# A change to a kernel

A Trainium2 kernel in Tile. Each change is traced through the code before it is run; then its result is given, and at the end why.

## The inputs

The reference program's inputs, by name, type and shape:

~~~text
x: float32 [6250, 128]
src: int32 [100000]
dst: int32 [100000]
edge_attr_16: float32 [100000, 16]
L0_gnn_Wk: float32 [128, 128]
L0_gnn_bk: float32 [128]
L0_gnn_Wq: float32 [128, 128]
L0_gnn_bq: float32 [128]
L0_gnn_Wv: float32 [128, 128]
L0_gnn_bv: float32 [128]
L0_gnn_Wa: float32 [128, 128]
L0_gnn_ba: float32 [128]
L0_gnn_rel_att: float32 [8, 16, 16]
L0_gnn_rel_msg: float32 [8, 16, 16]
L0_gnn_rel_pri: float32 [8]
L0_gnn_skip: float32 [1]
L1_gnn_We: float32 [16, 128]
L1_gnn_be: float32 [128]
L1_gnn_W1: float32 [4, 128, 128]
L1_gnn_b1: float32 [4, 128]
L1_gnn_W2: float32 [4, 128, 128]
L1_gnn_b2: float32 [4, 128]
L1_gnn_gamma: float32 [4, 128]
L1_gnn_beta: float32 [4, 128]
L2_gnn_W1: float32 [128, 128]
L2_gnn_b1: float32 [128]
L2_gnn_W2: float32 [128, 128]
L2_gnn_b2: float32 [128]
L3_gnn_W: float32 [128, 128]
L3_gnn_W_self: float32 [128, 128]
~~~

## The kernel

This version passes the check below. Parts that the changes do not touch are left out, as marked.

~~~python
from contextlib import ExitStack
import concourse.bass as bass
import concourse.tile as tile
from concourse import mybir
from concourse.masks import make_identity
from concourse._compat import with_exitstack
F32 = mybir.dt.float32
I32 = mybir.dt.int32
AF = mybir.ActivationFunctionType
ALU = mybir.AluOpType
AX = mybir.AxisListType
PSUM = bass.MemoryType.PSUM
DRAM = bass.MemoryType.DRAM
P = 128
N = 6250
E = 100000
D = 128
NB = 49
NFULL = N // P
NTAIL = N - NFULL * P
H = 8
DK = D // H
EC = 16
LAYERS = 4
LN_EPS = 1e-5
BIG = 1e30
G = 2
GS = G * P
GSHIFT = GS.bit_length() - 1
Q = 4
NT = -(-((E + NB * (GS - 1)) // GS * G) // 8) * 8
NG = NT // G
NO = NT // 8
PE_, EPP = 125, E // 125
# ... lines 35 to 41 stand in the diff
    ident = const.tile([P, P], F32)
    make_identity(nc, ident)
    col = const.tile([P, P], F32)
    nc.gpsimd.iota(col, pattern=[[1, P]], base=0, channel_multiplier=0,
                   allow_small_or_imprecise_dtypes=True)
    ones = const.tile([P, 1], F32)
    nc.vector.memset(ones, 1.0)
    def row_bcast(v, name, n):
        t = const.tile([P, n], F32, name=name)
        nc.sync.dma_start(t, bass.AP(tensor=v.tensor, offset=v.offset, ap=[[0, P], [1, n]]))
        return t
    x_sb = const.tile([P, NB, D], F32)
    h_sb = const.tile([P, NB, D], F32)
    src_sb = const.tile([P, NT], I32)
    lo_sb = const.tile([P, NT], F32)
    gblk = const.tile([1, NG], I32)
    deg = const.tile([P, NB], F32)
    stats = const.tile([P, NB, 2], F32)
    rstd = const.tile([P, NB, 1], F32)
    nc.vector.memset(x_sb[:, NFULL, :], 0.0)
    nc.sync.dma_start(x_sb[:, :NFULL, :],
                      a["x"][:NFULL * P, :].rearrange("(b p) f -> p b f", p=P))
    nc.sync.dma_start(x_sb[:NTAIL, NFULL, :], a["x"][NFULL * P:, :])
    rec_d = dram.tile([NT * P, RW], I32, name="rec_d")
    rec_view = rec_d.rearrange("(p t) w -> p t w", t=NT)
    def table(name):
        return dram.tile([NB * P, D], F32, name=name)
    def table_rows(t, c0, c1):
        return t[c0 * P:c1 * P, :].rearrange("(b p) f -> p b f", p=P)
    CHUNKS = [(c, min(c + 4, NB)) for c in range(0, NB, 4)]
    def sort_edges():
        with tc.tile_pool(name="sort", bufs=1) as sp, tc.tile_pool(name="sortw", bufs=3) as sw, \
                tc.tile_pool(name="sortp", bufs=1, space=PSUM) as pp:
            CH = 110
            pad = sp.tile([P, CH, RW], I32)
            nc.vector.memset(pad, 0)
            nc.vector.memset(pad[:, :, 1:2].bitcast(F32), -1.0)
            for c in range(0, NT, CH):
                nc.sync.dma_start(rec_view[:, c:c + CH, :], pad[:, :min(CH, NT - c), :])
            dst_i = sp.tile([PE_, EPP], I32)
            nc.sync.dma_start(dst_i, a["dst"].rearrange("(p j) -> p j", j=EPP))
            src_i = sp.tile([PE_, EPP], I32)
            nc.sync.dma_start(src_i, a["src"].rearrange("(p j) -> p j", j=EPP))
            rec = sp.tile([PE_, EPP, RW], I32)
            ea = a["edge_attr_16"].rearrange("(p j) w -> p j w", j=EPP)
            EH = EPP // 8
            for c in range(0, EPP, EH):
                part = sw.tile([PE_, EH, EC], F32, name="ea_part", bufs=2)
                nc.sync.dma_start(part, ea[:, c:c + EH, :])
                nc.scalar.copy(rec[:, c:c + EH, 2:].bitcast(F32), part)
            tmp_i = sp.tile([PE_, EPP], I32)
# ... lines 93 to 95 left out
            hi_i = sp.tile([PE_, EPP], I32)
            nc.vector.tensor_scalar(hi_i, dst_i, 7, None, op0=ALU.logical_shift_right)
            hi = sp.tile([PE_, EPP], F32)
            nc.vector.tensor_copy(hi, hi_i)
            cnt = sp.tile([PE_, NB], F32)
            for b in range(NB):
                m = sw.tile([PE_, EPP], F32, name="m")
                nc.vector.tensor_scalar(m, hi, float(b), None, op0=ALU.is_equal)
                nc.vector.tensor_reduce(cnt[:, b:b + 1], m, AX.X, ALU.add)
            rowi = sp.tile([P, 1], F32)
            nc.gpsimd.iota(rowi, pattern=[[0, 1]], base=0, channel_multiplier=1,
                           allow_small_or_imprecise_dtypes=True)
            before = sp.tile([P, P], F32)
            nc.vector.tensor_scalar(before, col, rowi, None, op0=ALU.is_gt)
            upto = sp.tile([P, P], F32)
            nc.vector.tensor_scalar(upto, col, rowi, None, op0=ALU.is_ge)
# ... lines 112 to 122 left out
            end = sp.tile([NB, 1], F32)
            nc.vector.tensor_copy(end, end_p)
            gi = sp.tile([NB, NG], F32)
            nc.gpsimd.iota(gi, pattern=[[1, NG]], base=0, channel_multiplier=0,
                           allow_small_or_imprecise_dtypes=True)
# ... lines 128 to 162 left out
        with tc.tile_pool(name="slots", bufs=2) as sp:
# ... lines 164 to 170 left out
    def inverse_roots(eps):
        nc.vector.tensor_scalar(rstd, stats[:, :, 1:2], eps, None, op0=ALU.add)
        nc.scalar.activation(rstd, rstd, AF.Sqrt)
        nc.vector.reciprocal(rstd, rstd)
    def block_stats(pool, src, b):
        st = pool.tile([P, 6], F32, name="bnst")
        nc.vector.bn_stats(st, src)
        nc.vector.bn_aggr(stats[:, b, :], st)
    def normalized(dst, src, b):
        nc.vector.tensor_scalar(dst, src, stats[:, b, 0:1], rstd[:, b, :],
                                op0=ALU.subtract, op1=ALU.mult)
    def ln_relu(pool, tab=None):
        for b in range(NB):
            block_stats(pool, x_sb[:, b, :], b)
        inverse_roots(LN_EPS)
        for c0, c1 in CHUNKS:
            for b in range(c0, c1):
                normalized(h_sb[:, b, :], x_sb[:, b, :], b)
            nc.scalar.activation(h_sb[:, c0:c1, :], h_sb[:, c0:c1, :], AF.Relu)
            if tab is not None:
                nc.sync.dma_start(table_rows(tab, c0, c1), h_sb[:, c0:c1, :])
    def transposed(pool, psum, src, c0, c1):
        pt = psum.tile([P, 4, P], F32, name="pt")
        for b in range(c0, c1):
            nc.tensor.transpose(pt[:, b - c0, :], src[:, b, :D], ident)
        t = pool.tile([P, 4, P], F32, name="hT")
        nc.scalar.copy(t[:, :c1 - c0, :], pt[:, :c1 - c0, :])
        return t
    def onehot(pool, t0):
        oh = pool.tile([P, Q, P], F32, name="oh")
        nc.vector.tensor_tensor(oh, col[:, None, :].to_broadcast([P, Q, P]),
                                lo_sb[:, t0:t0 + Q, None].to_broadcast([P, Q, P]), ALU.is_equal)
        return oh
    def gather(pool, tab, t0):
        xg = pool.tile([P, Q, D], F32, name="xg")
        for j in range(Q):
            nc.gpsimd.indirect_dma_start(
                out=xg[:, j, :], out_offset=None, in_=tab,
                in_offset=bass.IndirectOffsetOnAxis(ap=src_sb[:, t0 + j:t0 + j + 1], axis=0))
        return xg
    users = {}
    def block_of(engine, g):
        load = lambda: engine.value_load(gblk[0:1, g:g + 1], min_val=0, max_val=NB - 1)
        before = users.setdefault(engine.engine, [])
# ... lines 215 to 221 left out
        ps = psum.tile([P, Q // G, w], F32, name="agg")
# ... lines 223 to 232 left out
    def layer0():
        pre = "L0_gnn_"
        k_tab, v_tab = table("k_tab"), table("v_tab")
        with tc.tile_pool(name="l0", bufs=1) as lp:
# ... lines 237 to 243 left out
            with tc.tile_pool(name="l0q", bufs=1) as qp:
                q_sb = qp.tile([P, NB, D], F32)
                sc = qp.tile([P, NT, H], F32)
                with tc.tile_pool(name="l0w", bufs=1) as wp, \
                        tc.tile_pool(name="l0d", bufs=3) as dp, \
# ... lines 249 to 271 left out
                        pt = pp.tile([P, 4, P], F32, name="pt")
# ... lines 273 to 275 left out
                        pw = pp.tile([P, 3, D], F32, name="pq")
# ... lines 277 to 295 left out
                            pq = pp.tile([P, 3, D], F32, name="pq")
# ... lines 297 to 303 left out
                with tc.tile_pool(name="pa", bufs=3) as ep, \
                        tc.tile_pool(name="pam", bufs=2) as mp, \
# ... lines 306 to 309 left out
                        po = pp.tile([P, Q, P], F32, name="po")
                        for j in range(Q):
                            nc.tensor.transpose(po[:, j, :], oh[:, j, :], ident)
                        ohT = ep.tile([P, Q, P], F32, name="ohT")
# ... lines 314 to 316 left out
                        pq = pp.tile([P, Q, D], F32, name="pq")
# ... lines 318 to 324 left out
                        prod = ep.tile([P, Q, D], F32, name="prod")
# ... lines 326 to 353 left out
                        po = pp.tile([P, Q, P], F32, name="po")
                        for j in range(Q):
                            nc.tensor.transpose(po[:, j, :], oh[:, j, :], ident)
                        ohT = ep.tile([P, Q, P], F32, name="ohT")
# ... lines 358 to 368 left out
                        wv = ep.tile([P, Q, CW], F32, name="wv")
# ... lines 370 to 378 left out
            with tc.tile_pool(name="l0e", bufs=3) as dp, \
# ... lines 380 to 389 left out
                    po = pp.tile([P, 4, D], F32, name="po")
# ... lines 391 to 402 left out
    accp = ctx.enter_context(tc.tile_pool(name="accp", bufs=1))
    acc = accp.tile([P, NB, D], F32)
    def layer1():
        pre = "L1_gnn_"
        with tc.tile_pool(name="l1", bufs=1) as lp:
# ... lines 408 to 423 left out
            with tc.tile_pool(name="l1r", bufs=2) as rp, \
# ... lines 425 to 432 left out
                    pt = pp.tile([P, 4, P], F32, name="pt")
# ... lines 434 to 438 left out
            for l in range(LAYERS):
# ... lines 440 to 451 left out
                        ev = ep.tile([P, Q, D], F32, name="ev")
# ... lines 453 to 461 left out
                with tc.tile_pool(name="l1n", bufs=3) as dp, \
                        tc.tile_pool(name="l1np", bufs=2, space=PSUM) as pp:
                    for c0, c1 in CHUNKS:
                        n = c1 - c0
                        hT = transposed(dp, pp, acc, c0, c1)
                        p1 = pp.tile([P, 4, P], F32, name="p1")
# ... lines 468 to 470 left out
                        nc.scalar.activation(s[:, :n, :], p1[:, :n, :], AF.Silu,
                                             bias=b1[:, l:l + 1])
                        p2 = pp.tile([P, 4, D], F32, name="p2")
# ... lines 474 to 483 left out
                    for c0, c1 in CHUNKS:
# ... lines 485 to 487 left out
                        hc = h_sb[:, c0:c1, :]
# ... lines 489 to 497 left out
    layer1()
    def plain_pass(tab, name):
        with tc.tile_pool(name=name, bufs=3) as ep, \
                tc.tile_pool(name=name + "p", bufs=2, space=PSUM) as pp:
            for t0 in range(0, NT, Q):
                xg = gather(ep, tab, t0)
                oh = onehot(ep, t0)
                segment_add(pp, acc, t0, oh, xg, D)
    def layer2():
        pre = "L2_gnn_"
        with tc.tile_pool(name="l2", bufs=1) as lp:
            dinv = lp.tile([P, NB, 1], F32)
            nc.vector.tensor_scalar(dinv[:, :, 0], deg, 1.0, None, op0=ALU.add)
            nc.scalar.activation(dinv, dinv, AF.Sqrt)
            nc.vector.reciprocal(dinv, dinv)
            for l in (1, 2):
                w = lp.tile([P, D], F32, name=f"w{l}")
                nc.sync.dma_start(w, a[pre + f"W{l}"])
                bias = row_bcast(a[pre + f"b{l}"], f"l2b{l}", D)
                tab = table(f"l2_tab{l}")
                with tc.tile_pool(name=f"l2d{l}", bufs=3) as dp, \
                        tc.tile_pool(name=f"l2dp{l}", bufs=2, space=PSUM) as pp:
                    if l == 1:
                        ln_relu(dp)
                    for c0, c1 in CHUNKS:
                        hT = transposed(dp, pp, h_sb, c0, c1)
                        ph = pp.tile([P, 4, D], F32, name="ph")
                        for b in range(c0, c1):
                            nc.tensor.matmul(ph[:, b - c0, :], hT[:, b - c0, :], w,
                                             start=True, stop=True)
                        n = c1 - c0
                        nc.vector.tensor_tensor(acc[:, c0:c1, :], ph[:, :n, :],
                                                dinv[:, c0:c1, :].to_broadcast([P, n, D]),
                                                ALU.mult)
                        nc.sync.dma_start(table_rows(tab, c0, c1), acc[:, c0:c1, :])
                plain_pass(tab, f"l2e{l}")
                for c0, c1 in CHUNKS:
                    n = c1 - c0
                    hc = h_sb[:, c0:c1, :]
                    nc.vector.tensor_tensor(hc, acc[:, c0:c1, :],
                                            dinv[:, c0:c1, :].to_broadcast([P, n, D]), ALU.mult)
                    nc.vector.tensor_tensor(hc, hc, bias[:, None, :].to_broadcast([P, n, D]),
                                            ALU.add)
                    nc.scalar.activation(hc, hc, AF.Relu)
                    if l == 2:
                        nc.vector.tensor_tensor(x_sb[:, c0:c1, :], x_sb[:, c0:c1, :], hc, ALU.add)
    layer2()
    def layer3():
        pre = "L3_gnn_"
        with tc.tile_pool(name="l3", bufs=1) as lp:
            w = lp.tile([P, 2, D], F32)
            nc.sync.dma_start(w[:, 0, :], a[pre + "W"])
            nc.sync.dma_start(w[:, 1, :], a[pre + "W_self"])
            tab = table("l3_tab")
            with tc.tile_pool(name="l3d", bufs=3) as dp, \
                    tc.tile_pool(name="l3dp", bufs=2, space=PSUM) as pp:
                ln_relu(dp)
                for c0, c1 in CHUNKS:
                    n = c1 - c0
                    hT = transposed(dp, pp, h_sb, c0, c1)
                    ts = dp.tile([P, 4, D], F32, name="ts")
                    for b in range(c0, c1):
                        ph = pp.tile([P, 2, D], F32, name="ph")
                        nc.tensor.matmul(ph, hT[:, b - c0, :], w, start=True, stop=True)
                        nc.scalar.copy(ts[:, b - c0, :], ph[:, 0, :])
                        nc.vector.tensor_tensor(acc[:, b, :], ph[:, 1, :], x_sb[:, b, :], ALU.add)
                    nc.sync.dma_start(table_rows(tab, c0, c1), ts[:, :n, :])
            plain_pass(tab, "l3e")
            nc.sync.dma_start(out[:NFULL * P, :].rearrange("(b p) f -> p b f", p=P),
# ... lines 567 to 572 stand in the diff
                               "rel_msg", "rel_pri", "skip")]
    + ["L1_gnn_" + n for n in ("We", "be", "W1", "b1", "W2", "b2", "gamma", "beta")]
    + ["L2_gnn_" + n for n in ("W1", "b1", "W2", "b2")]
    + ["L3_gnn_" + n for n in ("W", "W_self")]
)
def kernel(**inputs):
    import numpy as _np
    import concourse.bacc as _bacc
    from concourse.bass_utils import run_bass_kernel_spmd as _run
    nc = _bacc.Bacc("TRN2", target_bir_lowering=False, num_devices=1)
    arrays, args = {}, {}
    for name in _INS:
        v = _np.ascontiguousarray(inputs[name])
        arrays[f"in_{name}"] = v
        args[name] = nc.dram_tensor(f"in_{name}", v.shape, mybir.dt.from_np(v.dtype),
                                    kind="ExternalInput").ap()
    out = nc.dram_tensor("out", (N, D), F32, kind="ExternalOutput").ap()
    with tile.TileContext(nc) as tc:
        gnn_stack(tc, args, out)
    r = _run(nc, [arrays], core_ids=[0])
    return r.results[0]["out"]
~~~

## The check

Each version is built for the chip and then run in the instruction-level simulator with its race detector on. The run must end, and the outputs must be finite and agree with the reference within bounds. A version can fail by a data race, a semaphore race, a deadlock, NaN or inf, wrong values, a read of memory that it has not written, or a refusal by the build. The simulator fills memory that was never written with NaN and refuses most reads of bytes that still belong to an earlier tile. Tile gives a tile its slot at its first write; tiles of one tag take their slots in the order in which the code first writes them, while other ready work may be reordered; a deadlock over slots is found when the kernel is built. The race detector takes semaphore waits and drains, with what follows from them, as order. Queue order serves between TensorE's matmuls and transposes, except in the row-tile case below; on another engine it does not order a compute instruction's write after an earlier compute instruction's read, whatever the distance. It also counts as data races, when nothing orders them, two engines on one PSUM bank and 32-partition quadrant, reads included; two matmuls from different row tiles of one tiling mode into one bank and quadrant; and two Pool instructions in which different Q7 cores both read or both write the same 16 partitions, the cores being counted from each operand's start partition. A wait on an engine's compute instruction covers its earlier compute instructions. Most reads of SBUF or PSUM bytes last written under another tensor's name are refused, padding included.

## Change 1, to the kernel above

~~~diff
--- before.py
+++ after.py
@@ -35,7 +35,7 @@
 RW = 2 + EC
 CW = D + H + 1
 @with_exitstack
-def gnn_stack(ctx: ExitStack, tc: tile.TileContext, a: dict, out: bass.AP):
+def general(ctx: ExitStack, tc: tile.TileContext, a: dict, out: bass.AP):
     nc = tc.nc
     const = ctx.enter_context(tc.tile_pool(name="const", bufs=1))
     dram = ctx.enter_context(tc.tile_pool(name="dram", bufs=1, space=DRAM))
@@ -567,6 +567,631 @@
                               acc[:, :NFULL, :])
             nc.sync.dma_start(out[NFULL * P:, :], acc[:NTAIL, NFULL, :])
     layer3()
+T = 784
+G4 = 4
+NG4 = T // G4
+GE = G4 * P
+EP = T * P
+NN = NB * P
+WMAX = NN - P
+PB = 16
+PN = PB * P
+PARTS = 4
+PT = T // PARTS
+CT = 14
+CW2 = CT * P
+CPP = PT // CT
+OFF = CW2 + 1
+K2 = 12
+DPAD = OFF + EP + CW2 + 2
+def node_rows(ap, b0, b1):
+    if b1 <= PB:
+        return ap[:PN, :].rearrange("(l b) f -> l b f", b=PB)[:, b0:b1, :]
+    return ap[b0 * P:b1 * P, :].rearrange("(b l) f -> l b f", l=P)
+def flag_irregular(tc, a, pool):
+    nc = tc.nc
+    dst = a["dst"]
+    R, C = 125, E // 125
+    d = pool.tile([R, C + 1], I32, name="fl_d")
+    nc.vector.memset(d[:, C:], N)
+    nc.sync.dma_start(d[:, :C], dst.rearrange("(p j) -> p j", j=C))
+    nc.scalar.dma_start(d[:R - 1, C:], dst[C:].rearrange("(p j) -> p j", j=C)[:, 0:1])
+    g = pool.tile([1, NG4, 2], I32, name="fl_g")
+    full = E // GE
+    for i, e in enumerate((0, GE - 1)):
+        nc.sync.dma_start(g[:, :full, i],
+                          dst[:full * GE].rearrange("(o g e) -> o g e", o=1, e=GE)[:, :, e])
+    nc.vector.tensor_copy(g[:, full, 0:1], g[:, full - 1, 1:2])
+    nc.scalar.dma_start(g[:, full, 0:1], dst[full * GE:full * GE + 1].rearrange("(o e) -> o e", o=1))
+    nc.scalar.dma_start(g[:, full, 1:2], dst[E - 1:E].rearrange("(o e) -> o e", o=1))
+    nch = T // CT
+    c = pool.tile([1, nch, 2], I32, name="fl_c")
+    for i, e in enumerate((0, CW2 - 1)):
+        nc.scalar.dma_start(c[:, :nch - 1, i],
+                            dst[:(nch - 1) * CW2].rearrange("(o g e) -> o g e", o=1, e=CW2)[:, :, e])
+    nc.sync.dma_start(c[:, nch - 1, 0:1], dst[(nch - 1) * CW2:(nch - 1) * CW2 + 1].rearrange("(o e) -> o e", o=1))
+    nc.sync.dma_start(c[:, nch - 1, 1:2], dst[E - 1:E].rearrange("(o e) -> o e", o=1))
+    bad = pool.tile([R, C], F32, name="fl_bad")
+    nc.vector.tensor_tensor(bad, d[:, :C], d[:, 1:], ALU.is_gt)
+    cnt = pool.tile([P, 3], F32, name="fl_cnt")
+    nc.vector.memset(cnt, 0.0)
+    nc.vector.tensor_reduce(cnt[:R, 0:1], bad, AX.X, ALU.max)
+    gs = pool.tile([1, NG4], F32, name="fl_gs")
+    nc.vector.tensor_tensor(gs, g[:, :, 1], g[:, :, 0], ALU.subtract)
+    nc.vector.tensor_scalar(gs, gs, float(P - 1), None, op0=ALU.is_gt)
+    nc.vector.tensor_reduce(cnt[0:1, 1:2], gs, AX.X, ALU.max)
+    cs = pool.tile([1, nch], F32, name="fl_cs")
+    nc.vector.tensor_tensor(cs, c[:, :, 1], c[:, :, 0], ALU.is_equal)
+    nc.vector.tensor_reduce(cnt[0:1, 2:3], cs, AX.X, ALU.max)
+    one = pool.tile([P, 1], F32, name="fl_one")
+    nc.vector.memset(one, 1.0)
+    tot = pool.tile([1, 1], F32, name="fl_tot")
+    flag = pool.tile([1, 1], I32, name="fl")
+    with tc.tile_pool(name="flp", bufs=1, space=PSUM) as pp:
+        ps = pp.tile([1, 3], F32, name="fl_ps")
+        nc.tensor.matmul(ps, one, cnt, start=True, stop=True)
+        nc.vector.tensor_reduce(tot, ps, AX.X, ALU.add)
+        nc.vector.tensor_scalar(flag, tot, 0.0, None, op0=ALU.is_gt)
+    return flag
+@with_exitstack
+def fast(ctx: ExitStack, tc: tile.TileContext, a: dict, out: bass.AP):
+    nc = tc.nc
+    BF16 = mybir.dt.bfloat16
+    const = ctx.enter_context(tc.tile_pool(name="f_const", bufs=1))
+    dram = ctx.enter_context(tc.tile_pool(name="f_dram", bufs=1, space=DRAM))
+    psum = ctx.enter_context(tc.tile_pool(name="f_ps", bufs=2, space=PSUM))
+    wk = ctx.enter_context(tc.tile_pool(name="f_wk", bufs=3))
+    def bank(tag, shape, bufs=2):
+        return psum.tile(shape, F32, name=tag, bufs=bufs)
+    ident = const.tile([P, P], F32, name="ident")
+    make_identity(nc, ident)
+    col = const.tile([P, P], F32, name="col")
+    nc.gpsimd.iota(col, pattern=[[1, P]], base=0, channel_multiplier=0,
+                   allow_small_or_imprecise_dtypes=True)
+    rowi = const.tile([P, 1], F32, name="rowi")
+    nc.gpsimd.iota(rowi, pattern=[[0, 1]], base=0, channel_multiplier=1,
+                   allow_small_or_imprecise_dtypes=True)
+    shift = {}
+    for s in (H, -H):
+        shift[s] = const.tile([P, P], F32, name=f"shift{'u' if s > 0 else 'd'}")
+        nc.vector.tensor_scalar(shift[s], col, rowi, float(s), op0=ALU.subtract, op1=ALU.is_equal)
+    none = {}
+    for s, op in ((H, ALU.is_lt), (-H, ALU.is_ge)):
+        none[s] = const.tile([P, 1], F32, name=f"none{'u' if s > 0 else 'd'}")
+        nc.vector.tensor_scalar(none[s], rowi, float(s % P), -BIG, op0=op, op1=ALU.mult)
+    def row_bcast(v, name, n, pool=const):
+        t = pool.tile([P, n], F32, name=name)
+        nc.sync.dma_start(t, bass.AP(tensor=v.tensor, offset=v.offset, ap=[[0, P], [1, n]]))
+        return t
+    x_sb = const.tile([P, NB, D], F32, name="x_sb")
+    acc = const.tile([P, NN], F32, name="acc")
+    stats = const.tile([P, NB, 2], F32, name="stats")
+    rstd = const.tile([P, NB, 1], F32, name="rstd")
+    src_row = const.tile([P, T], I32, name="src_row")
+    rel = const.tile([P, T], F32, name="rel")
+    w_i = const.tile([1, NG4], I32, name="w_i")
+    cnts = const.tile([P, NG4], F32, name="cnts")
+    CHUNKS = [(c, min(c + 4, NB)) for c in range(0, NB, 4)]
+    def cols(t, b0, b1):
+        if b1 <= PB:
+            return t[:, :PN].rearrange("f (l b) -> f b l", b=PB)[:, b0:b1, :]
+        return t[:, b0 * P:b1 * P].rearrange("f (b l) -> f b l", l=P)
+    srcp = dram.tile([EP], I32, name="srcp")
+    dstp = dram.tile([DPAD], I32, name="dstp")
+    def load_x():
+        nc.vector.memset(x_sb[:, NFULL, :], 0.0)
+        nc.sync.dma_start(x_sb[:, :PB, :], node_rows(a["x"], 0, PB))
+        nc.scalar.dma_start(x_sb[:, PB:NFULL, :], node_rows(a["x"], PB, NFULL))
+        nc.sync.dma_start(x_sb[:NTAIL, NFULL, :], a["x"][NFULL * P:, :])
+    def load_edges():
+        row = lambda ap: ap.rearrange("(o e) -> o e", o=1)
+        nc.sync.dma_start(srcp[:E].rearrange("(p j) -> p j", j=800),
+                          a["src"].rearrange("(p j) -> p j", j=800))
+        nc.scalar.dma_start(dstp[OFF:OFF + E].rearrange("(p j) -> p j", j=800),
+                            a["dst"].rearrange("(p j) -> p j", j=800))
+        with tc.tile_pool(name="f_ld", bufs=1) as lp:
+            neg = lp.tile([1, OFF], I32, name="negpad")
+            nc.vector.memset(neg, -1)
+            nc.scalar.dma_start(row(dstp[:OFF]), neg)
+            z = lp.tile([1, EP - E], I32, name="zpad")
+            nc.vector.memset(z, 0)
+            nc.sync.dma_start(row(srcp[E:]), z)
+            big = lp.tile([1, DPAD - OFF - E], I32, name="bigpad")
+            nc.vector.memset(big, N)
+            nc.scalar.dma_start(row(dstp[OFF + E:]), big)
+            TR = 112
+            tmp = lp.tile([P, T], F32, name="srcf")
+            dstf = lp.tile([P, T], F32, name="dstf")
+            for ap, o in ((srcp[:], tmp), (dstp[OFF:OFF + EP], dstf)):
+                raw = lp.tile([TR, T // TR, P], I32, name="raw", bufs=2)
+                nc.sync.dma_start(raw, ap.rearrange("(k q e) -> q k e", q=TR, e=P))
+                rf = lp.tile([TR, T // TR, P], F32, name="rf", bufs=2)
+                nc.vector.tensor_copy(rf, raw)
+                for k in range(0, T // TR, 4):
+                    n = min(4, T // TR - k)
+                    pt = bank("pt", [P, 4, P])
+                    for i in range(n):
+                        nc.tensor.transpose(pt[:, i, :TR], rf[:, k + i, :], ident[:TR, :TR])
+                    nc.scalar.copy(o[:, k * TR:(k + n) * TR].rearrange("p (k q) -> p k q", q=TR),
+                                   pt[:, :n, :TR])
+            nc.vector.tensor_copy(src_row, tmp)
+            w_b = lp.tile([P, NG4], I32, name="w_b")
+            nc.sync.dma_start(w_b, bass.AP(tensor=dstp.tensor, offset=dstp.offset + OFF,
+                                           ap=[[0, P], [GE, NG4]]))
+            nc.vector.tensor_scalar(w_b, w_b, float(WMAX), None, op0=ALU.min)
+            nc.vector.tensor_copy(w_i, w_b[0:1, :])
+            nc.vector.tensor_tensor(rel.rearrange("p (g t) -> p g t", t=G4),
+                                    dstf.rearrange("p (g t) -> p g t", t=G4),
+                                    w_b[:, :, None].to_broadcast([P, NG4, G4]), ALU.subtract)
+            wl = const.tile([P, NG4], F32, name="wl")
+            nc.vector.tensor_scalar(wl, w_b, rowi, None, op0=ALU.add)
+        return wl
+    def inverse_roots(eps=LN_EPS):
+        nc.vector.tensor_scalar(rstd, stats[:, :, 1:2], eps, None, op0=ALU.add)
+        nc.scalar.activation(rstd, rstd, AF.Sqrt)
+        nc.vector.reciprocal(rstd, rstd)
+    def block_stats(src, b):
+        st = wk.tile([P, 6], F32, name="bnst", bufs=4)
+        nc.vector.bn_stats(st, src)
+        nc.vector.bn_aggr(stats[:, b, :], st)
+    def normalized(dst, src, b):
+        nc.vector.tensor_scalar(dst, src, stats[:, b, 0:1], rstd[:, b, :],
+                                op0=ALU.subtract, op1=ALU.mult)
+    def ln_relu(tab=None):
+        for b in range(NB):
+            block_stats(x_sb[:, b, :], b)
+        inverse_roots()
+        for c0, c1 in CHUNKS:
+            for b in range(c0, c1):
+                normalized(h_sb[:, b, :], x_sb[:, b, :], b)
+            nc.scalar.activation(h_sb[:, c0:c1, :], h_sb[:, c0:c1, :], AF.Relu)
+            if tab is not None:
+                nc.sync.dma_start(node_rows(tab, c0, c1), h_sb[:, c0:c1, :])
+    def transposed(src, c0, c1, base=0):
+        pt = bank("pt", [P, 4, P])
+        for b in range(c0, c1):
+            nc.tensor.transpose(pt[:, b - c0, :], src[:, b - base, :], ident)
+        t = wk.tile([P, 4, P], F32, name="hT", tag="k2", bufs=K2)
+        nc.scalar.copy(t[:, :c1 - c0, :], pt[:, :c1 - c0, :])
+        return t
+    users = {}
+    def windows(engine, g):
+        load = lambda: nc.values_load_multi_w_load_instructions(
+            w_i[0:1, g:g + 4], engines=[engine.engine], min_val=0, max_val=WMAX,
+            skip_runtime_bounds_check_because="the windows are clamped to this range")[1]
+        before = users.setdefault(engine.engine, [])
+        if len(before) < 8:
+            return load()
+        with tc.issue_after(before[-8]):
+            return load()
+    def used(engine, i):
+        users[engine.engine].append(i.ins)
+    def gather(tab, g, w, name):
+        t = wk.tile([P, G4, w], F32, name=name, tag="k4" if w > D else "k2",
+                    bufs=4 if w > D else K2)
+        for j in range(G4):
+            c = g * G4 + j
+            nc.gpsimd.indirect_dma_start(
+                out=t[:, j, :], out_offset=None, in_=tab[:],
+                in_offset=bass.IndirectOffsetOnAxis(ap=src_row[:, c:c + 1], axis=0))
+        return t
+    def onehot(g):
+        oh = wk.tile([P, G4, P], F32, name="oh", tag="k2", bufs=K2)
+        nc.vector.tensor_tensor(oh, col[:, None, :].to_broadcast([P, G4, P]),
+                                rel[:, g * G4:(g + 1) * G4, None].to_broadcast([P, G4, P]),
+                                ALU.is_equal)
+        return oh
+    def scatter(g, msg, w):
+        oh = onehot(g)
+        ps = bank("agg", [P, P])
+        for j in range(G4):
+            nc.tensor.matmul(ps, msg[:, j, :], oh[:, j, :], start=(j == 0), stop=(j == G4 - 1))
+        av = acc[:, bass.ds(w, P)]
+        used(nc.vector, nc.vector.tensor_tensor(av, av, ps, ALU.add))
+    load_x()
+    wl = load_edges()
+    def layer0():
+        pre = "L0_gnn_"
+        kv_tab = dram.tile([NN, 2 * D], F32, name="kv_tab")
+        q_tab = dram.tile([NN, D], F32, name="q_tab")
+        v_d = dram.tile([P, T, D], F32, name="v_d")
+        with tc.tile_pool(name="f_l0", bufs=1) as lp:
+            wa = lp.tile([P, D], F32, name="wa")
+            with tc.tile_pool(name="f_l0w", bufs=1) as wp:
+                w_all = wp.tile([P, 3, D], F32, name="w_all")
+                b_all = wp.tile([P, 3, D], F32, name="b_all")
+                pri = row_bcast(a[pre + "rel_pri"], "pri", H, wp)
+                nc.vector.tensor_scalar(pri, pri, 1.0 / float(DK) ** 0.5, None, op0=ALU.mult)
+                wq = wp.tile([P, D], F32, name="wq")
+                nc.sync.dma_start(wq, a[pre + "Wq"])
+                bq = row_bcast(a[pre + "bq"], "bq", D, wp)
+                pri_b = pri[:, :, None].to_broadcast([P, H, DK])
+                for o, s in ((w_all, wq), (b_all, bq)):
+                    nc.vector.tensor_tensor(o[:, 0, :].rearrange("p (h d) -> p h d", h=H),
+                                            s.rearrange("p (h d) -> p h d", h=H), pri_b,
+                                            ALU.mult)
+                for i, (w, r) in enumerate((("k", "rel_att"), ("v", "rel_msg"))):
+                    bd = wp.tile([P, D], F32, name=f"bd{w}")
+                    nc.vector.memset(bd, 0.0)
+                    for h in range(H):
+                        s = slice(h * DK, (h + 1) * DK)
+                        nc.sync.dma_start(bd[s, s], a[pre + r][h])
+                    w0 = wp.tile([P, D], F32, name=f"w0{w}")
+                    nc.sync.dma_start(w0, a[pre + "W" + w])
+                    b0 = wp.tile([P, 1], F32, name=f"b0{w}")
+                    nc.sync.dma_start(b0, a[pre + "b" + w].rearrange("(p o) -> p o", o=1))
+                    pt = bank("pt", [P, 4, P])
+                    nc.tensor.transpose(pt[:, 0, :], w0, ident)
+                    w0t = wp.tile([P, D], F32, name=f"w0t{w}")
+                    nc.scalar.copy(w0t, pt[:, 0, :])
+                    pw = bank("pq", [P, 4, P])
+                    nc.tensor.matmul(pw[:, 0, :], w0t, bd, start=True, stop=True)
+                    nc.tensor.matmul(pw[:, 1, :], b0.to_broadcast([P, P]), bd,
+                                     start=True, stop=True)
+                    nc.scalar.copy(w_all[:, 1 + i, :], pw[:, 0, :])
+                    nc.scalar.copy(b_all[:, 1 + i, :], pw[:, 1, :])
+                gate = row_bcast(a[pre + "skip"], "gate", 1, wp)
+                nc.scalar.activation(gate, gate, AF.Sigmoid)
+                beta = wp.tile([P, 1], F32, name="beta")
+                nc.vector.tensor_scalar(beta, gate, -1.0, 1.0, op0=ALU.mult, op1=ALU.add)
+                nc.sync.dma_start(wa, a[pre + "Wa"])
+                nc.vector.tensor_scalar(wa, wa, gate, None, op0=ALU.mult)
+                ba = row_bcast(a[pre + "ba"], "ba", D, wp)
+                nc.vector.tensor_scalar(ba, ba, gate, None, op0=ALU.mult)
+                for b in range(NB):
+                    block_stats(x_sb[:, b, :], b)
+                inverse_roots()
+                for c0, c1 in CHUNKS:
+                    n = c1 - c0
+                    hc = wk.tile([P, 4, D], F32, name="hc", tag="k2", bufs=K2)
+                    for b in range(c0, c1):
+                        normalized(hc[:, b - c0, :], x_sb[:, b, :], b)
+                    nc.scalar.activation(hc[:, :n, :], hc[:, :n, :], AF.Relu)
+                    hT = transposed(hc, c0, c1, c0)
+                    kvs = wk.tile([P, 4, 2 * D], F32, name="kvs", tag="k4", bufs=4)
+                    qs = wk.tile([P, 4, D], F32, name="qs", tag="k2", bufs=K2)
+                    for b in range(c0, c1):
+                        pq = bank("pq", [P, 3, D])
+                        nc.tensor.matmul(pq, hT[:, b - c0, :], w_all, start=True, stop=True)
+                        nc.vector.tensor_tensor(qs[:, b - c0, :], pq[:, 0, :], b_all[:, 0, :], ALU.add)
+                        nc.vector.tensor_tensor(
+                            kvs[:, b - c0, :].rearrange("p (i f) -> p i f", i=2), pq[:, 1:, :],
+                            b_all[:, 1:, :], ALU.add)
+                    nc.sync.dma_start(node_rows(kv_tab, c0, c1), kvs[:, :n, :])
+                    nc.scalar.dma_start(node_rows(q_tab, c0, c1), qs[:, :n, :])
+                    xc = x_sb[:, c0:c1, :]
+                    nc.vector.scalar_tensor_tensor(xc, hc[:, :n, :], beta, xc,
+                                                   op0=ALU.mult, op1=ALU.add)
+                    nc.vector.tensor_tensor(xc, xc, ba[:, None, :].to_broadcast([P, n, D]), ALU.add)
+            nc.vector.memset(acc, 0.0)
+            NCH = T // CT
+            sc = lp.tile([P, CT, NCH + 2, H], F32, name="sc")
+            nc.vector.memset(sc[:, :, 0, :], 0.0)
+            nc.vector.memset(sc[:, :, NCH + 1, :], 0.0)
+            def scores(g, w, drow):
+                kv = gather(kv_tab, g, 2 * D, "kv")
+                qw = wk.tile([P, D], F32, name="qw", bufs=4)
+                used(nc.sync, nc.sync.dma_start(qw, q_tab[bass.ds(w, P), :]))
+                nc.scalar.dma_start(v_d[:, g * G4:(g + 1) * G4, :], kv[:, :, D:])
+                ohT = wk.tile([P, GE], F32, name="ohT", tag="k2", bufs=K2)
+                nc.vector.tensor_scalar(ohT, drow, wl[:, g:g + 1], None, op0=ALU.is_equal,
+                                        op1=ALU.add, accum_out=cnts[:, g:g + 1])
+                pq = bank("pq", [P, G4, D])
+                for j in range(G4):
+                    nc.tensor.matmul(pq[:, j, :], ohT[:, j * P:(j + 1) * P], qw,
+                                     start=True, stop=True)
+                prod = wk.tile([P, G4, D], F32, name="prod", tag="k2", bufs=K2)
+                nc.vector.tensor_tensor(prod, pq, kv[:, :, :D], ALU.mult)
+                t, end = g * G4, (g + 1) * G4
+                while t < end:
+                    c, i = t // CT, t % CT
+                    n = min(end - t, CT - i)
+                    j = t - g * G4
+                    nc.vector.tensor_reduce(
+                        sc[:, i:i + n, 1 + c, :],
+                        prod[:, j:j + n, :].rearrange("p t (h d) -> p t h d", h=H), AX.X, ALU.add)
+                    t += n
+            def softmax(k, att):
+                e0 = k * PT * P
+                with tc.tile_pool(name=f"f_sm{k}", bufs=1) as sp:
+                    raw = sp.tile([P, CW2 + 2], I32, name="raw")
+                    nc.sync.dma_start(raw, bass.AP(
+                        tensor=dstp.tensor, offset=dstp.offset + e0,
+                        ap=[[CW2, CPP + 2], [0, H], [1, CW2 + 2]]))
+                    neg = sp.tile([P, CW2 + 1], F32, name="neg")
+                    nc.vector.tensor_tensor(neg, raw[:, :CW2 + 1], raw[:, 1:], ALU.subtract)
+                    cont = raw.bitcast(F32)[:, :CW2]
+                    nc.vector.tensor_scalar(cont, neg[:, :CW2], 0.0, None, op0=ALU.is_equal)
+                    nc.vector.tensor_scalar(neg, neg, BIG, None, op0=ALU.mult)
+                    first, last = neg[:, :CW2], neg[:, 1:]
+                    s = sp.tile([P, CW2], F32, name="s")
+                    sc4 = sc[:, :, k * CPP:(k + 1) * CPP + 2, :].rearrange("p i j h -> p i (j h)")
+                    for i in range(0, CT, 4):
+                        n = min(4, CT - i)
+                        pt = bank("pt", [P, 4, P])
+                        for q in range(n):
+                            nc.tensor.transpose(pt[:, q, :], sc4[:, i + q, :], ident)
+                        nc.scalar.copy(s[:, i * P:(i + n) * P], pt[:, :n, :])
+                    def carried(o, flags, v, back, op0, op1, empty):
+                        r = (lambda t: t[:, ::-1]) if back else (lambda t: t)
+                        nc.vector.tensor_tensor_scan(r(o), r(flags), r(v), empty, op0, op1)
+                        end = o[:, 0:1] if back else o[:, CW2 - 1:]
+                        pc = bank("carry", [P, 1], 1)
+                        by = -H if back else H
+                        nc.tensor.matmul(pc, shift[by], end, start=True, stop=True)
+                        c = sp.tile([P, 1], F32, name="c", bufs=2)
+                        if op1 == ALU.max:
+                            nc.vector.tensor_tensor(c, pc, none[by], ALU.add)
+                        else:
+                            nc.vector.tensor_copy(c, pc)
+                        nc.vector.tensor_tensor_scan(r(o), r(flags), r(v), c, op0, op1)
+                    f = sp.tile([P, CW2], F32, name="f")
+                    m = sp.tile([P, CW2], F32, name="m")
+                    carried(f, first, s, False, ALU.add, ALU.max, -BIG)
+                    carried(m, last, f, True, ALU.add, ALU.max, -BIG)
+                    nc.vector.tensor_tensor(s, s, m, ALU.subtract)
+                    nc.scalar.activation(s, s, AF.Exp)
+                    carried(f, cont, s, False, ALU.mult, ALU.add, 0.0)
+                    carried(m, last, f, True, ALU.add, ALU.max, -BIG)
+                    nc.vector.reciprocal(m, m)
+                    nc.vector.tensor_tensor(s, s, m, ALU.mult)
+                    att4 = att.rearrange("p (j i) h -> p i j h", i=CT)
+                    for i in range(0, CT, 4):
+                        n = min(4, CT - i)
+                        pt = bank("pt", [P, 4, P])
+                        for q in range(n):
+                            nc.tensor.transpose(pt[:, q, :], s[:, (i + q) * P:(i + q + 1) * P],
+                                                ident)
+                            nc.scalar.copy(att4[:, i + q, :, :],
+                                           pt[:, q, H:-H].rearrange("p (j h) -> p j h", h=H))
+            def values(g, w, att, t):
+                v = wk.tile([P, G4, D], F32, name="v", tag="k2", bufs=K2)
+                nc.sync.dma_start(v, v_d[:, g * G4:(g + 1) * G4, :])
+                v4 = v.rearrange("p t (h d) -> p (t h) d", h=H)
+                at = att[:, t:t + G4, :].rearrange("p t h -> p (t h)")
+                nc.vector.tensor_tensor(v4, v4, at[:, :, None].to_broadcast([P, G4 * H, DK]),
+                                        ALU.mult)
+                scatter(g, v, w)
+            def part_scores(k, n):
+                for g in range(k, k + n):
+                    if g % 4 == 0:
+                        part_scores.ws = windows(nc.sync, g)
+                        dr = lp.tile([P, 4 * GE], I32, name="drow", bufs=2)
+                        nc.sync.dma_start(dr, bass.AP(
+                            tensor=dstp.tensor, offset=dstp.offset + OFF + g * GE,
+                            ap=[[0, P], [1, 4 * GE]]))
+                        part_scores.dr = dr
+                    i = g % 4
+                    scores(g, part_scores.ws[i], part_scores.dr[:, i * GE:(i + 1) * GE])
+            def part_values(k, att):
+                for g in range(k * PT // G4, (k + 1) * PT // G4):
+                    if g % 4 == 0 or g == k * PT // G4:
+                        part_values.wv = windows(nc.vector, g // 4 * 4)
+                    values(g, part_values.wv[g % 4], att, g * G4 - k * PT)
+            done = 0
+            for k in range(PARTS):
+                n = min(NG4, -(-((k + 1) * PT + CT) // G4))
+                part_scores(done, n - done)
+                done = n
+                att = lp.tile([P, PT, H], F32, name="att", bufs=2)
+                softmax(k, att)
+                part_values(k, att)
+            for c0, c1 in CHUNKS:
+                n = c1 - c0
+                po = bank("pq", [P, 4, D])
+                av = cols(acc, c0, c1)
+                for b in range(n):
+                    nc.tensor.matmul(po[:, b, :], av[:, b, :], wa, start=True, stop=True)
+                xc = x_sb[:, c0:c1, :]
+                nc.vector.tensor_tensor(xc, xc, po[:, :n, :], ALU.add)
+    layer0()
+    late = ctx.enter_context(tc.tile_pool(name="f_late", bufs=1))
+    h_sb = late.tile([P, NB, D], F32, name="h_sb")
+    degT = late.tile([P, NN], F32, name="degT")
+    def degrees():
+        nc.vector.memset(degT, 0.0)
+        for g in range(NG4):
+            if g % 4 == 0:
+                ws = windows(nc.vector, g)
+            ps = bank("agg", [P, P])
+            nc.tensor.matmul(ps, cnts[:, g:g + 1].to_broadcast([P, P]), ident,
+                             start=True, stop=True)
+            dv = degT[:, bass.ds(ws[g % 4], P)]
+            used(nc.vector, nc.vector.tensor_tensor(dv, dv, ps, ALU.add))
+    def layer1():
+        pre = "L1_gnn_"
+        ea_d = dram.tile([P, T, D], F32, name="ea_d")
+        tabs = [dram.tile([NN, D], F32, name=f"x_tab{i}") for i in range(2)]
+        with tc.tile_pool(name="f_l1", bufs=1) as lp:
+            with tc.tile_pool(name="f_l1e", bufs=1) as ep:
+                we = ep.tile([P, 8, D], F32, name="we")
+                nc.vector.memset(we, 0.0)
+                for j in range(8):
+                    nc.sync.dma_start(we[j * EC:(j + 1) * EC, j, :], a[pre + "We"])
+                be = row_bcast(a[pre + "be"], "be", D, ep)
+                eav = a["edge_attr_16"]
+                for t0 in range(0, T, 8):
+                    r = wk.tile([P, 8, EC], F32, name="ea_r", bufs=4)
+                    full = min(8, E // P - t0)
+                    if full < 8:
+                        nc.vector.memset(r, 0.0)
+                    if full > 0:
+                        nc.scalar.dma_start(r[:, :full, :], eav[t0 * P:(t0 + full) * P, :].rearrange(
+                            "(t e) c -> e t c", e=P))
+                    if full < 8:
+                        tail = E - E // P * P
+                        nc.scalar.dma_start(r[:tail, full, :], eav[E // P * P:, :])
+                    pt = bank("pt", [P, 4, P])
+                    nc.tensor.transpose(pt[:, 0, :], r.rearrange("p t c -> p (t c)"), ident)
+                    rT = wk.tile([P, P], F32, name="ea_rT")
+                    nc.scalar.copy(rT, pt[:, 0, :])
+                    for j in range(0, 8, 4):
+                        pe = bank("pq", [P, 4, D])
+                        nc.tensor.matmul(pe, rT, we[:, j:j + 4, :], start=True, stop=True)
+                        ev = wk.tile([P, 4, D], F32, name="ea_v", tag="k2", bufs=K2)
+                        nc.vector.tensor_tensor(ev, pe, be[:, None, :].to_broadcast([P, 4, D]),
+                                                ALU.add)
+                        nc.scalar.activation(ev, ev, AF.Silu)
+                        nc.sync.dma_start(ea_d[:, t0 + j:t0 + j + 4, :], ev)
+            w1 = lp.tile([P, LAYERS, D], F32, name="w1")
+            nc.sync.dma_start(w1, a[pre + "W1"].rearrange("l i o -> i l o"))
+            w2 = lp.tile([P, LAYERS, D], F32, name="w2")
+            nc.sync.dma_start(w2, a[pre + "W2"].rearrange("l i o -> i l o"))
+            b1 = lp.tile([P, LAYERS], F32, name="b1")
+            nc.sync.dma_start(b1, a[pre + "b1"].rearrange("l o -> o l"))
+            b2 = row_bcast(a[pre + "b2"], "b2", LAYERS * D, lp)
+            gamma = row_bcast(a[pre + "gamma"], "gamma", LAYERS * D, lp)
+            beta = row_bcast(a[pre + "beta"], "beta", LAYERS * D, lp)
+            ln_relu(tabs[0])
+            degrees()
+            for l in range(LAYERS):
+                ls = slice(l * D, (l + 1) * D)
+                for c0, c1 in CHUNKS:
+                    pt = bank("pt", [P, 4, P])
+                    for b in range(c0, c1):
+                        nc.tensor.transpose(pt[:, b - c0, :], h_sb[:, b, :], ident)
+                    nc.scalar.copy(cols(acc, c0, c1), pt[:, :c1 - c0, :])
+                tab = tabs[l % 2]
+                for g in range(NG4):
+                    if g % 4 == 0:
+                        wv = windows(nc.vector, g)
+                    xg = gather(tab, g, D, "xg")
+                    ev = wk.tile([P, G4, D], F32, name="ev", tag="k2", bufs=K2)
+                    nc.sync.dma_start(ev, ea_d[:, g * G4:(g + 1) * G4, :])
+                    nc.vector.tensor_tensor(ev, ev, xg, ALU.add)
+                    nc.scalar.activation(ev, ev, AF.Relu)
+                    scatter(g, ev, wv[g % 4])
+                last = l == LAYERS - 1
+                for c0, c1 in CHUNKS:
+                    n = c1 - c0
+                    p1 = bank("pq", [P, 4, P])
+                    nc.tensor.matmul(p1[:, :n, :], w1[:, l, :], cols(acc, c0, c1),
+                                     start=True, stop=True)
+                    s = wk.tile([P, 4, P], F32, name="hT", tag="k2", bufs=K2)
+                    nc.scalar.activation(s[:, :n, :], p1[:, :n, :], AF.Silu, bias=b1[:, l:l + 1])
+                    p2 = bank("pt", [P, 4, D])
+                    for b in range(n):
+                        nc.tensor.matmul(p2[:, b, :], s[:, b, :], w2[:, l, :],
+                                         start=True, stop=True)
+                    y = h_sb[:, c0:c1, :]
+                    nc.vector.tensor_tensor(y, y, p2[:, :n, :], ALU.add)
+                    nc.vector.tensor_tensor(y, y, b2[:, None, ls].to_broadcast([P, n, D]), ALU.add)
+                    for b in range(c0, c1):
+                        block_stats(h_sb[:, b, :], b)
+                inverse_roots()
+                for c0, c1 in CHUNKS:
+                    n = c1 - c0
+                    for b in range(c0, c1):
+                        normalized(h_sb[:, b, :], h_sb[:, b, :], b)
+                    hc = h_sb[:, c0:c1, :]
+                    nc.vector.tensor_tensor(hc, hc, gamma[:, None, ls].to_broadcast([P, n, D]),
+                                            ALU.mult)
+                    nc.vector.tensor_tensor(hc, hc, beta[:, None, ls].to_broadcast([P, n, D]),
+                                            ALU.add)
+                    if last:
+                        nc.vector.tensor_tensor(x_sb[:, c0:c1, :], x_sb[:, c0:c1, :], hc, ALU.add)
+                    else:
+                        nc.sync.dma_start(node_rows(tabs[(l + 1) % 2], c0, c1), hc)
+    layer1()
+    def plain_pass(tab):
+        for g in range(NG4):
+            if g % 4 == 0:
+                wv = windows(nc.vector, g)
+            scatter(g, gather(tab, g, D, "xg"), wv[g % 4])
+    def layer2():
+        pre = "L2_gnn_"
+        with tc.tile_pool(name="f_l2", bufs=1) as lp:
+            nc.vector.tensor_scalar(degT, degT, 1.0, None, op0=ALU.add)
+            nc.scalar.activation(degT, degT, AF.Sqrt)
+            nc.vector.reciprocal(degT, degT)
+            dinv = lp.tile([P, NB, 1], F32, name="dinv")
+            for c0, c1 in CHUNKS:
+                pt = bank("pt", [P, 4, P])
+                dv = cols(degT, c0, c1)
+                for b in range(c0, c1):
+                    nc.tensor.transpose(pt[:, b - c0, :], dv[:, b - c0, :], ident)
+                nc.scalar.copy(dinv[:, c0:c1, :], pt[:, :c1 - c0, 0:1])
+            ln_relu()
+            for l in (1, 2):
+                w = lp.tile([P, D], F32, name=f"w{l}")
+                nc.sync.dma_start(w, a[pre + f"W{l}"])
+                bias = lp.tile([P, 1], F32, name=f"l2b{l}")
+                nc.sync.dma_start(bias, a[pre + f"b{l}"].rearrange("(p o) -> p o", o=1))
+                tab = dram.tile([NN, D], F32, name=f"l2_tab{l}")
+                for c0, c1 in CHUNKS:
+                    n = c1 - c0
+                    hT = transposed(h_sb, c0, c1)
+                    ph = bank("pq", [P, 4, D])
+                    for b in range(n):
+                        nc.tensor.matmul(ph[:, b, :], hT[:, b, :], w, start=True, stop=True)
+                    t = wk.tile([P, 4, D], F32, name="t", tag="k2", bufs=K2)
+                    nc.vector.tensor_tensor(t[:, :n, :], ph[:, :n, :],
+                                            dinv[:, c0:c1, :].to_broadcast([P, n, D]), ALU.mult)
+                    nc.sync.dma_start(node_rows(tab, c0, c1), t[:, :n, :])
+                    pt = bank("pt", [P, 4, P])
+                    nc.tensor.matmul(pt[:, :n, :], w, hT[:, :n, :], start=True, stop=True)
+                    nc.vector.tensor_tensor(cols(acc, c0, c1), pt[:, :n, :], cols(degT, c0, c1),
+                                            ALU.mult)
+                plain_pass(tab)
+                for c0, c1 in CHUNKS:
+                    n = c1 - c0
+                    o = wk.tile([P, 4, P], F32, name="o", tag="k2", bufs=K2)
+                    nc.vector.tensor_tensor(o[:, :n, :], cols(acc, c0, c1), cols(degT, c0, c1),
+                                            ALU.mult)
+                    nc.scalar.activation(o[:, :n, :], o[:, :n, :], AF.Relu, bias=bias)
+                    pt = bank("pt", [P, 4, P])
+                    for b in range(n):
+                        nc.tensor.transpose(pt[:, b, :], o[:, b, :], ident)
+                    if l == 1:
+                        nc.scalar.copy(h_sb[:, c0:c1, :], pt[:, :n, :])
+                    else:
+                        nc.vector.tensor_tensor(x_sb[:, c0:c1, :], x_sb[:, c0:c1, :],
+                                                pt[:, :n, :], ALU.add)
+    layer2()
+    def layer3():
+        pre = "L3_gnn_"
+        with tc.tile_pool(name="f_l3", bufs=1) as lp:
+            w = lp.tile([P, 2, D], F32, name="w3")
+            nc.sync.dma_start(w[:, 0, :], a[pre + "W"])
+            nc.sync.dma_start(w[:, 1, :], a[pre + "W_self"])
+            tab = dram.tile([NN, D], F32, name="l3_tab")
+            ln_relu()
+            for c0, c1 in CHUNKS:
+                n = c1 - c0
+                hT = transposed(h_sb, c0, c1)
+                t = wk.tile([P, 4, D], F32, name="t", tag="k2", bufs=K2)
+                ph = bank("pq", [P, 4, D])
+                po = bank("pt", [P, 4, D])
+                for b in range(n):
+                    nc.tensor.matmul(ph[:, b, :], hT[:, b, :], w[:, 0, :], start=True, stop=True)
+                for b in range(n):
+                    nc.tensor.matmul(po[:, b, :], hT[:, b, :], w[:, 1, :], start=True, stop=True)
+                nc.scalar.copy(t[:, :n, :], ph[:, :n, :])
+                nc.sync.dma_start(node_rows(tab, c0, c1), t[:, :n, :])
+                nc.vector.tensor_tensor(x_sb[:, c0:c1, :], x_sb[:, c0:c1, :], po[:, :n, :], ALU.add)
+            nc.vector.memset(acc, 0.0)
+            plain_pass(tab)
+            for c0, c1 in CHUNKS:
+                n = c1 - c0
+                pt = bank("pt", [P, 4, P])
+                av = cols(acc, c0, c1)
+                for b in range(n):
+                    nc.tensor.transpose(pt[:, b, :], av[:, b, :], ident)
+                xc = x_sb[:, c0:c1, :]
+                nc.vector.tensor_tensor(xc, xc, pt[:, :n, :], ALU.add)
+                full = min(c1, NFULL)
+                if full > c0:
+                    nc.sync.dma_start(node_rows(out, c0, full), x_sb[:, c0:full, :])
+            nc.sync.dma_start(out[NFULL * P:, :], x_sb[:NTAIL, NFULL, :])
+    layer3()
+def gnn_stack(tc: tile.TileContext, a: dict, out: bass.AP):
+    nc = tc.nc
+    with tc.tile_pool(name="flag", bufs=1) as pool:
+        irregular = nc.values_load(flag_irregular(tc, a, pool), min_val=0, max_val=1)
+        with tc.If(irregular < 1) as cmp:
+            fast(tc, a, out)
+        with cmp.Else():
+            general(tc, a, out)
 _INS = (
     ["x", "src", "dst", "edge_attr_16"]
     + ["L0_gnn_" + n for n in ("Wk", "bk", "Wq", "bq", "Wv", "bv", "Wa", "ba", "rel_att",
~~~

### Trace

1. Hunks in order.
 - Hunk 1: `gnn_stack` becomes `general`; body unchanged.
 - Hunk 2, constants: T=784, NG4=196, GE=512, EP=100352, CT=14, CW2=1792, CPP=14, OFF=1793, DPAD=103939.
 - `flag_irregular`: `fl_*` tiles, one PSUM tile in `flp`.
 - `fast`: pools `f_const`, `f_dram`, `f_ps`, `f_wk`; tags `pt`, `pq`, `agg` (2 banks each), `carry` (1), `k2` (12 slots), `k4` (4).
 - `load_edges`: `srcp`, `dstp`, `src_row`, `rel`, `w_i`, `wl`.
 - Layers 0 to 3: `kv_tab`, `q_tab`, `v_d`, `ea_d`, `sc`, `att`, `acc`, `degT`, `h_sb`.
 - New `gnn_stack`: an If/Else over the flag.

2. Flag tiles. full = 195 and 195·512 = 99840, so `g[:, :195, :]` comes from DMAs. Entry 195 is copied at index 0, then loaded at both indices. For `c`, 55·1792 = 98560, and entry 55 is loaded at both indices. `d[:, C:]` is memset on 125 rows, then rows 0 to 123 get dst[800:], which is 124·800 elements. Every byte read has a writer, and WAW on one tile is ordered by semaphores.

3. Is the flag faithful? Window use needs each group's span ≤127, and `gs > 127` tests that. The scans need a boundary inside each chunk, and `is_equal` tests the ends. Sortedness is tested by `d[:, :C] > d[:, 1:]`. These are the three conditions used later.

4. PSUM. 2+2+2+1 = 7 banks, and `flp` closes before the If. `[P,4,P]` F32 is 2048 bytes, one bank. The general branch opens its pools only after the fast ones close.

5. SBUF peak in `fast`, layer 0, softmax open.
 - `f_const`: ident, col, two shifts 2048; x_sb and acc 50176; stats and rstd 588; src_row and rel 6272; w_i, cnts, wl 2352; rowi and two none 12. Sum 61448.
 - `f_wk`: 12·2048 + 4·4096 = 40960; bnst 96; qw 2048; ea_r 2048; ea_rT 1536. Sum 46688.
 - `f_l0`: wa 512; sc 14·58·8·4 = 25984; drow 16384; att 2·6272 = 12544. Sum 55424.
 - `f_sm`: raw 7176, neg 7172, s, f, m 21504, c 8. Sum 35860.
 - `flag` stays open: 3204+1568+448+3200+12+784+224+4+4+4 = 9452.
 - Total 208872 bytes against about 208 KiB, so about 3,900 are free. Rounding some 50 tiles up to 32 bytes costs at most about 1600. It fits. The general branch gains only the 9452; its full sum cannot be formed, since lines are left out.

6. Later pools. `f_late` holds 50176 and `f_l1` about 10 KiB after `f_l0` closes: smaller than step 5.

7. `load_edges`. `srcp`: 100000 plus 352 zeros. `dstp`: 1793 of −1, 100000 real, 2146 of N; 1793+100000+2146 = 103939 = DPAD. All written. The view `(k q e) -> q k e` puts tile k·112+q in row q; transposing 112 rows with `ident[:TR, :TR]` fills column k·112+q. Seven k values run as 4 then 3. Right.

8. Windows. w = min(first dst, 6144), so w+127 ≤ 6271 < 6272. Group 195 starts at edge 99840, a real edge. Padding dst 6250 falls on a row that is never output, or outside the window where the one-hot is zero. `windows(..., g)` reads `w_i[g:g+4]`; the last is 192 to 195, in bounds. In part 1, scores start at g=53 with g=52's values saved, index 53%4 = 1. Values start at 49 and reload from 48, index 1. Right.

9. Score coverage. Part 0 scores ceil(210/4) = 53 groups, 212 tiles. Softmax reads sc chunk slots 0 to 15, whose last is chunk 14, tiles 196 to 209: written. Part 3 reads slots 42 to 57; slot 57 = NCH+1 is memset. Part 3 clips at 196 groups. No NaN.

10. Softmax load. Highest index 75264 + 15·1792 + 1793 = 103937 < 103939. Rows are 16·8 = 128. Row 1 starts at index 1792, edge −1, so `raw[:,1]` is edge 0. `cont` overwrites raw only after `neg` is formed; the tile is the same, so WAR is tracked. The source has three dims against a two-dim tile with equal element order; the Trainium skill does not say that the builder refuses it.

11. Scan algebra. `first` is 0 inside a segment and ≤ −1e30 at a start; the largest magnitude is about 6e33, so no overflow. `shift[H]` is 1 where m = k+8, so chunk j receives chunk j−1's end; rows below 8 get −BIG from `none`. The backward form is symmetric, with rows ≥120. Could a carry need two chunks? Each real chunk has a boundary, so the first scan's end value is already right. All-padding rows 0 and 15 are dropped by `H:-H`. The sum is at least the visible segment's exp(0)=1, so the reciprocal is finite.

12. `att4`: tile j·14+i; `pt[:, q, 8:120]` is 112 = 14·8. The strides match. Scatter: lhsT is edge×feature and rhs edge×node, giving feature×node, the layout of `acc`. One group of four matmuls opens per bank at a time, so `has_written` clearing hurts nothing.

13. Node permutation. Chunks to 16 use `(l b)` in `node_rows` and in `cols`; later chunks are plain. Loads, tables, acc and output agree; output blocks end at 48 and the 106-row tail is separate.

14. Counts. Every g writes `cnts[:, g]` through `accum_out` with op1 add. `degrees` multiplies the broadcast by ident, so column n holds cnts[n]. `degT` is memset first. Duplicate adds serialize on VectorE through semaphores on one tile.

15. Slots. k2 in a layer 1 trip: xg, ev, oh, three of twelve, each released by an instruction depending only on tiles of this trip or earlier ones. k4 holds one kv per trip. `issue_after(before[-8])` points at earlier instructions of the same engine. No cycle is seen.

16. Edge attributes. t0=776: full=5, `memset(r)` first, five tiles by DMA, 32 tail rows at index 5. Complete. L1 `p1` is 512 columns, one bank.

17. Engines. Pool does iota, identity and indirect DMA, with no PSUM operand. VectorE `tensor_tensor` never takes two PSUM inputs. DMAs do not cast: `drow`, `raw` are I32 from I32. Two-SBUF-input operations start at partition 0. Strided one-element DMAs such as `w_b` are slow, 25088 elements, far under 65,535 per engine.

18. Weighing. No fault was found. Riskiest new access: the halo reads of `sc` and `dstp` in `softmax`, closed by `-(-((k + 1) * PT + CT) // G4)`, the two slot memsets and DPAD. Residual risk lies in the builder: 4 KiB of spare SBUF, mismatched ranks, reversed views, the unseen sum of the general branch. Forecast: it passes.

Verdict before the run: it passes the check (chance of passing: 73 in 100).

### Result

The version passed the check.

## Why change 1 passed

A near version produced NaN or inf:

~~~text
NonfiniteError: m_2448 has 2 nonfinite elements, 0.0008719308035714285%
~~~

From that version to this one:

~~~diff
--- before.py
+++ after.py
@@ -656,4 +656,8 @@
         shift[s] = const.tile([P, P], F32, name=f"shift{'u' if s > 0 else 'd'}")
         nc.vector.tensor_scalar(shift[s], col, rowi, float(s), op0=ALU.subtract, op1=ALU.is_equal)
+    none = {}
+    for s, op in ((H, ALU.is_lt), (-H, ALU.is_ge)):
+        none[s] = const.tile([P, 1], F32, name=f"none{'u' if s > 0 else 'd'}")
+        nc.vector.tensor_scalar(none[s], rowi, float(s % P), -BIG, op0=op, op1=ALU.mult)
     def row_bcast(v, name, n, pool=const):
         t = pool.tile([P, n], F32, name=name)
@@ -914,7 +918,11 @@
                         end = o[:, 0:1] if back else o[:, CW2 - 1:]
                         pc = bank("carry", [P, 1], 1)
-                        nc.tensor.matmul(pc, shift[-H if back else H], end, start=True, stop=True)
+                        by = -H if back else H
+                        nc.tensor.matmul(pc, shift[by], end, start=True, stop=True)
                         c = sp.tile([P, 1], F32, name="c", bufs=2)
-                        nc.vector.tensor_copy(c, pc)
+                        if op1 == ALU.max:
+                            nc.vector.tensor_tensor(c, pc, none[by], ALU.add)
+                        else:
+                            nc.vector.tensor_copy(c, pc)
                         nc.vector.tensor_tensor_scan(r(o), r(flags), r(v), c, op0, op1)
                     f = sp.tile([P, CW2], F32, name="f")
~~~

The easiest place to break is the carry into chunk rows with no neighbour in `softmax`. `shift[H]` has nothing to copy into rows 0 to 7, and `shift[-H]` nothing into rows 120 to 127, so the matmul gives 0 there. Zero is the empty value of a sum but not of a max.

The near version copied that 0 into `c`. In a halo row whose outer segment is cut off, the running max then becomes at least 0. If the scores in that piece are far below zero, `Exp` of `s - m` likely underflows to 0 for every edge. The segment sum is then 0 and `nc.vector.reciprocal(m, m)` gives inf. The message fits: `m_2448` has 2 nonfinite elements, and 2 of 128·1792 = 229376 is the printed 0.00087 percent. The differing lines touch only this carry.

Here `nc.vector.tensor_tensor(c, pc, none[by], ALU.add)` adds -BIG in exactly those rows (`is_lt` 8, `is_ge` 120) and 0 elsewhere. The max is then one of the visible scores, so its exp is 1 and the sum is at least 1. The sum scan keeps `tensor_copy`, where 0 is right. `H:-H` drops the halo only after the reciprocal. The rule comes from the code's algebra; the message shows its breach.

On a chip. No chip run of this version is shown, and a pass in the simulator leaves that open.

The trace in hindsight. The forecast was right. Step 11 decided it: rows below 8 "get −BIG from `none`", the backward form mirrors this, and the sum is at least exp(0)=1. Step 18 named the halo reads of `sc` and `dstp` as riskiest, while the near version's failure concerned the carry value. The recount of step 5 again gives 208872 bytes. The pass settles its open doubts about spare SBUF, the three-dim source in step 10 and the reversed views. The space sum of the general branch rested on left-out lines; the build accepted it.

To carry over. When a scan is split into chunks with a matmul-shifted carry, check what rows without a neighbour receive: 0 suits a sum, but a max over values that can be far below zero, such as these scores, needs a hugely negative value, even in halo rows if they are dropped only after the exp and the reciprocal.
